# A change to a kernel

A Trainium2 kernel in Tile for eight cores. Each change is traced through the code before it is run; then its result is given, and at the end why.

## The inputs

From the reference program:

~~~python
kernel_name = 'mk_hybrid_d1_jaxref_r8_eeeca3'
~~~

The reference program's inputs, by name, type and shape, before any split over the cores:

~~~text
L0_attn_a_x: bfloat16 [4, 1024, 128]
L0_attn_a_wq: bfloat16 [128, 128]
L0_attn_a_aq: bfloat16 [16, 128]
L0_attn_a_bq: bfloat16 [128, 16]
L0_attn_a_wk: bfloat16 [128, 128]
L0_attn_a_ak: bfloat16 [16, 128]
L0_attn_a_bk: bfloat16 [128, 16]
L0_attn_a_wv: bfloat16 [128, 128]
L0_attn_a_av: bfloat16 [16, 128]
L0_attn_a_bv: bfloat16 [128, 16]
L0_attn_a_wo: bfloat16 [128, 128]
L0_attn_a_ao: bfloat16 [16, 128]
L0_attn_a_bo: bfloat16 [128, 16]
L0_attn_b_Wq: bfloat16 [128, 128]
L0_attn_b_bq: bfloat16 [128]
L0_attn_b_Wkd: bfloat16 [128, 64]
L0_attn_b_bkd: bfloat16 [64]
L0_attn_b_Wku: bfloat16 [32, 256]
L0_attn_b_bku: bfloat16 [256]
L0_attn_b_Wo: bfloat16 [128, 128]
L0_attn_b_bo: bfloat16 [128]
L0_ffn_router_w: bfloat16 [8, 128]
L0_ffn_w1: bfloat16 [8, 512, 128]
L0_ffn_w2: bfloat16 [8, 128, 512]
~~~

## The kernel

This version passes the check below.

~~~python
import math
import ml_dtypes
import numpy as np
import concourse.bass as bass
from concourse import mybir
BF = mybir.dt.bfloat16
F32 = mybir.dt.float32
U32 = mybir.dt.uint32
ACT = mybir.ActivationFunctionType
ALU = mybir.AluOpType
ET = mybir.EngineType
D = 128
H = 16
EPS = 1e-5
SCALE = 1.0 / math.sqrt(8.0)
KB = 1024
def input_shard_spec():
    return {"L0_attn_a_x": (("core_a", "core_b"), None, None)}
class Lane:
    def __init__(self):
        self.q = []
        self.due = 0.0
class Side:
    def __init__(self):
        self.lanes = [Lane(), Lane()]
        self.now = 0.0
    def add(self, gen, lane=0):
        ln = self.lanes[lane]
        if not ln.q:
            ln.due = self.now
        ln.q.append(gen)
    def step(self, lane=0):
        ln = self.lanes[lane]
        while ln.q:
            try:
                ln.due = max(ln.due, self.now) + next(ln.q[0])
                return True
            except StopIteration:
                ln.q.pop(0)
        return False
    def advance(self, dt):
        self.now += dt
        for i, ln in enumerate(self.lanes):
            while ln.q and ln.due <= self.now:
                self.step(i)
    def until(self, cond):
        while not cond():
            a = self.step(0)
            b = self.step(1)
            assert a or b
    def drain(self):
        while self.step(0) or self.step(1):
            pass
def kernel(tc, ins, outs):
    nc = tc.nc
    out = outs[0]
    groups = [list(range(8))]
    bf = ml_dtypes.bfloat16
    eye = np.eye(128, dtype=bf)
    hm = np.zeros((128, 16), np.float32)
    for p in range(128):
        hm[p, p // 8] = 1.0
    kk = np.arange(128)[:, None]
    qq = np.arange(64)[None, :]
    dm = np.stack([(kk <= 2 * qq + p) for p in range(2)]).astype(bf)
    eye_d = nc.inline_tensor(eye, name="eye_c")
    hm_d = nc.inline_tensor(hm, name="hm_c")
    dm_d = nc.inline_tensor(dm, name="dm_c")
    with (
        tc.sbuf_pool(name="cst", bufs=1) as cst,
        tc.sbuf_pool(name="wk", bufs=2) as wk,
        tc.sbuf_pool(name="pp", bufs=1) as pp,
        tc.psum_pool(name="ps", bufs=1) as ps,
    ):
        cnt = {"big": 0, "hp": 0, "y": 0}
        def big():
            i = cnt["big"] % 3
            cnt["big"] += 1
            return ps.tile([128, 1024], F32, name=f"big{i}", offset=i * 4 * KB)
        def hpt():
            i = cnt["hp"] % 2
            cnt["hp"] += 1
            return ps.tile([128, 1024], F32, name=f"hp{i}", offset=i * 4 * KB)
        def yt():
            i = cnt["y"] % 2
            cnt["y"] += 1
            return ps.tile([128, 2, 128], F32, name=f"y{i}", offset=(4 + i) * 2 * KB)
        def acct():
            return ps.tile([128, 2, H, 9], F32, name="acc", offset=12 * KB)
        def misc(shape, dt):
            return ps.tile(shape, dt, name="misc", offset=14 * KB)
        def pro(i, shape, dt):
            return ps.tile(shape, dt, name=f"pro{i}", offset=i * 2 * KB)
        SP, AC, PL = nc.sync, nc.scalar, nc.gpsimd
        xin = ins["L0_attn_a_x"]
        xk = cst.tile([128, 8, D], BF, name="xk")
        xv = xin[0].rearrange("(k p) d -> p k d", p=128)
        ident = cst.tile([128, 128], BF, name="ident")
        a4 = [cst.tile([64, 128], BF, name=f"a4_{i}") for i in range(2)]
        b4 = [cst.tile([128, 2, 32], BF, name=f"b4_{i}") for i in range(2)]
        w4 = cst.tile([128, 4, 128], BF, name="w4")
        hmt = cst.tile([128, 16], F32, name="hmt")
        dmt = cst.tile([128, 64], BF, name="dmt")
        xo = cst.tile([128, 4, D], BF, name="xo")
        warm = cst.tile([128, 512], BF, name="warm")
        names = ["q", "k", "v", "o"]
        for b in b4:
            nc.vector.memset(b[:], 0.0)
        nc.vector.memset(warm[:], 0.0)
        def ld(eng, dst, src):
            eng.dma_start(out=dst, in_=src)
        def ldw(eng, i):
            ld(eng, w4[:, i, :], ins[f"L0_attn_a_w{names[i]}"][:, :])
        def lda(eng, i):
            ld(eng, a4[i // 2][32 * (i % 2) : 32 * (i % 2) + 16, :], ins[f"L0_attn_a_a{names[i]}"][:, :])
        def ldb(eng, i):
            ld(eng, b4[i // 2][:, i % 2, 0:16], ins[f"L0_attn_a_b{names[i]}"][:, :])
        par_pe = nc.tensor.partition_id() % 2
        nc.scalar.preload_act_table_set("natural_log_exp_and_others")
        ld(SP, xk[:, 4:8, :], xv[:, 4:8, :])
        ld(AC, ident[:], eye_d[:, :])
        ldb(PL, 0)
        ldb(PL, 1)
        ldw(SP, 0)
        lda(AC, 0)
        ldw(SP, 1)
        lda(AC, 1)
        ld(SP, hmt[:], hm_d[:, :])
        ld(AC, xk[:, 0:4, :], xv[:, 0:4, :])
        ldb(PL, 2)
        ldb(PL, 3)
        ldw(SP, 2)
        lda(AC, 2)
        par = nc.sync.partition_id() % 2
        ld(SP, dmt[:], dm_d[bass.ds(par, 1), :, :].rearrange("a p f -> p (a f)"))
        ldw(SP, 3)
        lda(SP, 3)
        xov = xin[0].rearrange("(t p a) d -> a p t d", p=128, a=2)
        ld(SP, xo[:], xov[bass.ds(par, 1)].rearrange("a p t d -> (a p) t d"))
        rw = cst.tile([8, 128], BF, name="rw")
        ld(SP, rw[:], ins["L0_ffn_router_w"][:, :])
        w1t = cst.tile([128, 1, 4096], BF, name="w1t")
        w2t = cst.tile([128, 4, 1024], BF, name="w2t")
        nc.sync.dma_start_transpose(out=w1t[:], in_=ins["L0_ffn_w1"][:, :, :].rearrange("e f d -> (e f) d"))
        nc.sync.dma_start_transpose(out=w2t[:], in_=ins["L0_ffn_w2"][:, :, :].rearrange("e d f -> (e d) f"))
        wqb = cst.tile([128, 128], BF, name="wqb")
        ld(SP, wqb[:], ins["L0_attn_b_Wq"][:, :])
        wkd = cst.tile([128, 64], BF, name="wkd")
        ld(SP, wkd[:], ins["L0_attn_b_Wkd"][:, :])
        wku = cst.tile([65, 256], BF, name="wku")
        ld(SP, wku[0:32, :], ins["L0_attn_b_Wku"][:, :])
        ld(SP, wku[32:64, :], ins["L0_attn_b_Wku"][:, :])
        ld(SP, wku[64:65, :], ins["L0_attn_b_bku"][None, :])
        wob = cst.tile([128, 128], BF, name="wob")
        ld(SP, wob[:], ins["L0_attn_b_Wo"][:, :])
        bqb = cst.tile([128, 1], BF, name="bqb")
        ld(SP, bqb[:], ins["L0_attn_b_bq"][:, None])
        bkb = cst.tile([128, 1], BF, name="bkb")
        ld(SP, bkb[:], ins["L0_attn_b_bku"][0:128][:, None])
        bkd = cst.tile([64, 1], BF, name="bkd")
        ld(SP, bkd[:], ins["L0_attn_b_bkd"][:, None])
        bob = cst.tile([1, 128], BF, name="bob")
        ld(SP, bob[:], ins["L0_attn_b_bo"][None, :])
        ones1 = cst.tile([1, 128], BF, name="ones1")
        mhalf = cst.tile([128, 8], F32, name="mhalf")
        econ = cst.tile([128, 2], F32, name="econ")
        iot = cst.tile([128, 8], F32, name="iot")
        bkdf = cst.tile([64, 1], F32, name="bkdf")
        bkbf = cst.tile([128, 1], F32, name="bkbf")
        epst = cst.tile([128, 1], F32, name="epst")
        p0 = [pp.tile([128, 4, 256], BF, name=f"p0_{i}") for i in range(4)]
        p1 = [pp.tile([128, 4, 256], BF, name=f"p1_{i}") for i in range(3)]
        p2 = [pp.tile([128, 8, 128], BF, name=f"p2_{i}") for i in range(2)]
        p3 = [pp.tile([128, 16, 128], BF, name=f"p3_{i}") for i in range(1)]
        va = [cst.tile([128, 8, H, 9], BF, name=f"va{i}") for i in range(2)]
        qm = cst.tile([128, H, 512], BF, name="qm")
        kt = [cst.tile([128, 8, 128], BF, name=f"kt{i}") for i in range(2)]
        xr = [cst.tile([128, 2, D], F32, name=f"xr{i}") for i in range(2)]
        gla = [cst.tile([64, 8, 256], BF, name=f"gla{i}") for i in range(2)]
        gl = [cst.tile([65, 4, 64, 2], BF, name=f"gl{i}") for i in range(2)]
        bT = [cst.tile([64, 128], BF, name=f"bT{i}") for i in range(2)]
        weff = cst.tile([128, 4, 128], BF, name="weff")
        rT = cst.tile([128, 8], BF, name="rT")
        xnT = cst.tile([128, 1024], BF, name="xnT")
        qt = cst.tile([128, 512], BF, name="qt")
        sched = tc.manual_schedule(engines={ET.PE, ET.Activation, ET.DVE, ET.Pool})
        sched.__enter__()
        nc.vector.memset(epst[:], EPS)
        nc.gpsimd.memset(va[0][:, :, :, 8:9], 1.0)
        for t in p1:
            nc.gpsimd.memset(t[:, :, 0:64], 0.0)
        for t in p3:
            nc.gpsimd.memset(t[:, :, 0:64], 0.0)
        def init_late():
            nc.gpsimd.memset(mhalf[:], -0.5)
            nc.gpsimd.memset(econ[:], math.e)
            for e in range(8):
                nc.gpsimd.memset(iot[:, e : e + 1], float(e))
            nc.gpsimd.memset(va[1][:, :, :, 8:9], 1.0)
            for g in gl:
                nc.gpsimd.memset(g[64:65], 1.0)
            nc.gpsimd.memset(ones1[:], 1.0)
            nc.gpsimd.tensor_copy(bkdf[:], bkd[:])
            nc.gpsimd.tensor_copy(bkbf[:], bkb[:])
        lnt = []
        for g in range(2):
            lnt.append((
                cst.tile([128, 4, 6], F32, name=f"sta{g}"), cst.tile([128, 4, 2], F32, name=f"mva{g}"),
                cst.tile([128, 4], F32, name=f"rsa{g}"), cst.tile([128, 4, D], BF, name=f"xna{g}"),
            ))
        def ln_stats(g):
            st, mv, rs, xn = lnt[g]
            for t in range(4):
                nc.vector.bn_stats(st[:, t, :], xk[:, 4 * g + t, :])
                if t:
                    nc.vector.bn_aggr(mv[:, t - 1, :], st[:, t - 1, :])
                yield
            nc.vector.bn_aggr(mv[:, 3, :], st[:, 3, :])
        def ln_rstd(g):
            st, mv, rs, xn = lnt[g]
            nc.scalar.activation(rs[:], mv[:, :, 1], ACT.Ln, bias=epst[:])
            nc.scalar.activation(rs[:], rs[:], ACT.Exp, scale=-0.5)
        def ln_norm(g, t):
            st, mv, rs, xn = lnt[g]
            nc.vector.tensor_scalar(
                xn[:, t, :], xk[:, 4 * g + t, :], mv[:, t, 0:1], rs[:, t : t + 1], op0=ALU.subtract, op1=ALU.mult
            )
        def weights_a(i, pt):
            k = 32 * (i % 2)
            nc.tensor.matmul(pt, lhsT=w4[:, i, :], rhs=ident[:], start=True, stop=False)
            nc.tensor.matmul(
                pt, lhsT=a4[i // 2][k : k + 16, :], rhs=bT[i // 2][k : k + 16, :], start=False, stop=True
            )
        def q_proj(g, pt):
            nc.tensor.matmul(
                pt, lhsT=weff[:, 0, :],
                rhs=xnT[:, 512 * g : 512 * g + 512].rearrange("p (j a) -> p a j", a=2)[
                    :, bass.ds(par_pe, 1), :
                ].rearrange("p a j -> p (a j)"),
                start=True, stop=True,
            )
        def mask_q(src, h0, h1, half):
            for h in range(h0, h1):
                nc.vector.tensor_scalar(
                    qm[:, h, 256 * half : 256 * half + 256], src, hmt[:, h : h + 1], None, op0=ALU.mult
                )
        def mask_pool(src, h0, h1, half):
            nc.gpsimd.tensor_tensor(
                qm[:, h0:h1, 256 * half : 256 * half + 256],
                src.unsqueeze(1).to_broadcast([128, h1 - h0, 256]),
                hmt[:, h0:h1].unsqueeze(2).to_broadcast([128, h1 - h0, 256]), op=ALU.mult,
            )
        def v_proj(g, pt):
            for k in range(4):
                nc.tensor.matmul(
                    pt[:, k, :], lhsT=xnT[:, 128 * (4 * g + k) : 128 * (4 * g + k) + 128], rhs=weff[:, 2, :],
                    start=True, stop=True,
                )
        def b_t(i, pt):
            nc.tensor.matmul(pt, lhsT=b4[i][:].rearrange("p a b -> p (a b)"), rhs=ident[:], start=True, stop=True)
        wm = pro(6, [128, 512], F32)
        def warmup(n):
            for i in range(n):
                nc.tensor.matmul(wm[:, 0:128], lhsT=warm[:, 0:128], rhs=warm[:, 0:128], start=True, stop=True)
        warmup(28)
        list(ln_stats(1))
        ln_rstd(1)
        bps = pro(0, [64, 128], F32)
        b_t(0, bps[:])
        nc.scalar.mul(bT[0][:], bps[:], 1.0 / 16.0)
        wps = [pro(i, [128, 128], F32) for i in (1, 2, 3)]
        for i in range(2):
            weights_a(i, wps[i][:])
        nc.scalar.copy(weff[:, 0, :], wps[0][:])
        nc.scalar.copy(weff[:, 1, :], wps[1][:])
        tp = pro(4, [128, 4, 128], BF)
        for t in range(4):
            ln_norm(1, t)
            nc.tensor.transpose(tp[:, t, :], lnt[1][3][:, t, :], ident[:])
        ls0 = ln_stats(0)
        next(ls0)
        next(ls0)
        nc.vector.tensor_copy(xnT[:, 512:1024], tp[:].rearrange("p n f -> p (n f)"))
        bps = pro(0, [64, 128], F32)
        b_t(1, bps[:])
        nc.scalar.mul(bT[1][:], bps[:], 1.0 / 16.0)
        warmup(4)
        qp = pro(5, [128, 256], F32)
        q_proj(1, qp[:])
        kp = misc([128, 512], F32)
        nc.tensor.matmul(kp[:], lhsT=weff[:, 1, :], rhs=xnT[:, 512:1024], start=True, stop=True)
        weights_a(2, wps[2][:])
        next(ls0)
        nc.vector.tensor_copy(qt[:, 256:512], qp[:])
        nc.scalar.copy(kt[0][:, 4:8, :].rearrange("p k s -> p (k s)"), kp[:])
        nc.scalar.copy(weff[:, 2, :], wps[2][:])
        list(ls0)
        ln_rstd(0)
        warmup(6)
        mask_pool(qt[:, 256:512], 12, 16, 1)
        done = set()
        def start_v():
            vp = misc([128, 4, 128], F32)
            v_proj(1, vp)
            nc.scalar.copy(va[0][:, 4:8, :, 0:8], vp[:].rearrange("p k (h d) -> p k h d", h=H))
        def startup2():
            yield 0.6
            tp = misc([128, 4, 128], BF)
            for t in range(0, 4, 2):
                ln_norm(0, t)
                ln_norm(0, t + 1)
                yield 0.8
            for t in range(4):
                nc.tensor.transpose(tp[:, t, :], lnt[0][3][:, t, :], ident[:])
            yield 0.5
            nc.vector.tensor_copy(xnT[:, 0:512], tp[:].rearrange("p n f -> p (n f)"))
            yield 0.7
            kp = misc([128, 512], F32)
            nc.tensor.matmul(kp[:], lhsT=weff[:, 1, :], rhs=xnT[:, 0:512], start=True, stop=True)
            yield 0.5
            nc.vector.tensor_copy(kt[0][:, 0:4, :].rearrange("p k s -> p (k s)"), kp[:])
            yield 0.5
            vp = misc([128, 4, 128], F32)
            v_proj(0, vp)
            yield 0.5
            nc.vector.tensor_copy(va[0][:, 0:4, :, 0:8], vp[:].rearrange("p k (h d) -> p k h d", h=H))
            done.add("kv0")
            yield 0.6
            qp = misc([128, 256], F32)
            q_proj(0, qp[:])
            yield 0.6
            nc.vector.tensor_copy(qt[:, 0:256], qp[:])
            for h in range(4, 16, 4):
                mask_pool(qt[:, 0:256], h, h + 4, 0)
            init_late()
            for h in range(0, 4, 2):
                yield 0.6
                mask_q(qt[:, 0:256], h, h + 2, 0)
            done.add("q0")
            yield 0.6
            wps = misc([128, 128], F32)
            weights_a(3, wps[:])
            yield 0.6
            nc.vector.tensor_copy(weff[:, 3, :], wps[:])
            yield 0.6
            rps = misc([128, 8], F32)
            nc.tensor.matmul(rps[:], lhsT=rw[:], rhs=ident[0:8, 0:8], start=True, stop=True)
            yield 0.6
            nc.vector.tensor_copy(rT[:], rps[:])
            yield 0.6
        pc = [0, 0, 0, 0]
        def diag_units(half):
            u = []
            for r in range(4):
                nh = (4, 4, 8, 16)[r]
                for g in range(16 // nh):
                    u.append((half, 4 * half + r, r, range(nh * g, nh * g + nh)))
            return u
        def full_units():
            return [(1, kb, None, range(4 * g, 4 * g + 4)) for g in range(4) for kb in range(4)]
        def fill(pt, n):
            for i in range(n):
                nc.tensor.matmul(pt[:, 0:128], lhsT=warm[:, 0:128], rhs=warm[:, 0:128], start=True, stop=True)
        def attention(ktt, vat, side, after, before):
            units = diag_units(1) + full_units() + diag_units(0)
            n_u = len(units)
            sps, pts, accs = {}, {}, {}
            def views(u, sp):
                half, kb, r, heads = u
                nh = len(heads)
                if r == 1:
                    v = sp[:].rearrange("p (b f) -> p b f", b=2)[:, :, 0:384].rearrange("p b (j n) -> p b j n", j=2)
                    return v, (lambda j: v[:, j // 2, j % 2, :])
                v = sp[:].rearrange("p (j n) -> p j n", j=nh)
                return v, (lambda j: v[:, j, :])
            def scores(i):
                half, kb, r, heads = units[i]
                n = 256 if r is None else 256 - 64 * r
                before(i, units[i])
                sp = sps[i] = big()
                _, sv = views(units[i], sp)
                hi = 256 * half + 256
                for j, h in enumerate(heads):
                    nc.tensor.matmul(sv(j), lhsT=ktt[:, kb, :], rhs=qm[:, h, hi - n : hi], start=True, stop=True)
            def softexp(i):
                half, kb, r, heads = units[i]
                nh = len(heads)
                sp = sps.pop(i)
                v, _ = views(units[i], sp)
                ty = r or 0
                pool = (p0, p1, p2, p3)[ty]
                pt = pts[i] = pool[pc[ty] % len(pool)]
                pc[ty] += 1
                if ty == 1:
                    o = pt[:, :, 64:256].rearrange("p (b j) n -> p b j n", b=2)
                    dg = pt[:, :, 64:128]
                elif ty == 3:
                    o = pt[:, :, 64:128]
                    dg = o
                else:
                    o = pt[:]
                    dg = pt[:, :, 0:64]
                nc.scalar.activation(o, v, ACT.Exp, scale=SCALE)
                if r is not None:
                    nc.vector.tensor_tensor(
                        dg, dg, dmt[:].unsqueeze(1).to_broadcast([128, nh, 64]), op=ALU.mult
                    )
            def av(i):
                half, kb, r, heads = units[i]
                pt = pts.pop(i)
                last = i + 1 == n_u or units[i + 1][0] != half
                first = half not in accs
                if first:
                    accs[half] = acct()
                acc = accs[half]
                for j, h in enumerate(heads):
                    if (r or 0) < 2:
                        blocks = [(0, pt[:, j, 0:128]), (1, pt[:, j, 128:256])]
                    else:
                        blocks = [(1, pt[:, j, :])]
                    for t, ap in blocks:
                        nc.tensor.matmul(
                            acc[:, t, h, :], lhsT=ap, rhs=vat[:, kb, h, :],
                            start=first, stop=last, skip_group_check=True,
                        )
                        first = False
                if last:
                    after(half, acc)
            scores(0)
            scores(1)
            for i in range(n_u):
                dt = 0.24 if units[i][2] == 1 else 0.3
                softexp(i)
                side.advance(dt)
                if i + 2 < n_u:
                    scores(i + 2)
                side.advance(dt)
                if i >= 1:
                    av(i - 1)
                if i == n_u - 2:
                    fill(big(), 14)
                side.advance(dt)
            av(n_u - 1)
        def post_attn(half, acc, wo_ap, res, bias):
            rc = wk.tile([128, 2, H, 1], F32, name="rc")
            nc.vector.reciprocal(rc[:], acc[:, :, :, 8:9])
            cx = wk.tile([128, 2, H, 8], BF, name="cx")
            nc.vector.tensor_tensor(
                cx[:], acc[:, :, :, 0:8], rc[:].to_broadcast([128, 2, H, 8]), op=ALU.mult
            )
            def rest():
                yield 0.9
                tp = misc([128, 2, 128], BF)
                for t in range(2):
                    nc.tensor.transpose(tp[:, t, :], cx[:, t].rearrange("p h d -> p (h d)"), ident[:])
                yield 0.4
                cT = wk.tile([128, 2, 128], BF, name="cT")
                nc.vector.tensor_copy(cT[:], tp[:])
                yield 0.4
                yp = misc([128, 2, 128], F32)
                for t in range(2):
                    if bias is not None:
                        nc.tensor.matmul(yp[:, t, :], lhsT=ones1[:], rhs=bias, start=True, stop=False)
                    nc.tensor.matmul(yp[:, t, :], lhsT=cT[:, t, :], rhs=wo_ap, start=bias is None, stop=True)
                yield 0.4
                nc.vector.tensor_tensor(xr[half][:], yp[:], res, op=ALU.add)
                yield 0.5
            return rest()
        def ln_T(xt, dst, tag):
            st = wk.tile([128, 2, 6], F32, name=f"st{tag}")
            mv = wk.tile([128, 2, 2], F32, name=f"mv{tag}")
            rs = wk.tile([128, 2], F32, name=f"rs{tag}")
            xn = wk.tile([128, 2, D], BF, name=f"xn{tag}")
            for t in range(2):
                nc.vector.bn_stats(st[:, t, :], xt[:, t, :])
            for t in range(2):
                nc.vector.bn_aggr(mv[:, t, :], st[:, t, :])
            nc.vector.tensor_scalar(rs[:], mv[:, :, 1], EPS, None, op0=ALU.add)
            nc.gpsimd.tensor_tensor(rs[:], rs[:], mhalf[:, 0:2], op=ALU.pow)
            yield 2.0
            for t in range(2):
                nc.vector.tensor_scalar(
                    xn[:, t, :], xt[:, t, :], mv[:, t, 0:1], rs[:, t : t + 1], op0=ALU.subtract, op1=ALU.mult
                )
            yield 0.75
            tp = misc([128, 2, 128], BF)
            for t in range(2):
                nc.tensor.transpose(tp[:, t, :], xn[:, t, :], ident[:])
            yield 0.4
            nc.vector.tensor_copy(dst, tp[:].rearrange("p n f -> p (n f)"))
            yield 0.4
        def pre_moe(half, box):
            xT = wk.tile([128, 256], BF, name="xT")
            comb = wk.tile([128, 2, 8], F32, name="comb")
            yield from ln_T(xr[half], xT[:], "m")
            box.append((xT,))
            lp = misc([128, 2, 8], F32)
            for t in range(2):
                nc.tensor.matmul(lp[:, t, :], lhsT=xT[:, 128 * t : 128 * t + 128], rhs=rT[:], start=True, stop=True)
            yield 0.35
            mx = wk.tile([128, 2, 8], F32, name="mx")
            ix = wk.tile([128, 2, 8], U32, name="ix")
            dd = wk.tile([128, 2], F32, name="dd")
            ed = wk.tile([128, 2], F32, name="ed")
            for t in range(2):
                nc.vector.max(mx[:, t, :], lp[:, t, :])
            nc.vector.tensor_tensor(dd[:], mx[:, :, 1], mx[:, :, 0], op=ALU.subtract)
            nc.gpsimd.tensor_tensor(ed[:], econ[:], dd[:], op=ALU.pow)
            for t in range(2):
                nc.vector.max_index(ix[:, t, :], mx[:, t, :], lp[:, t, :])
            side.add(gates(mx, ix, ed, comb, box), 1)
            yield 0.1
        def gates(mx, ix, ed, comb, box):
            yield 0.7
            ixf = wk.tile([128, 2, 8], F32, name="ixf")
            nc.vector.tensor_copy(ixf[:], ix[:])
            o1 = wk.tile([128, 2, 8], F32, name="o1")
            oh = wk.tile([128, 2, 8], F32, name="oh")
            ib = iot[:].unsqueeze(1).to_broadcast([128, 2, 8])
            nc.vector.tensor_tensor(o1[:], ib, ixf[:, :, 0:1].to_broadcast([128, 2, 8]), op=ALU.is_equal)
            nc.vector.tensor_tensor(oh[:], ib, ixf[:, :, 1:2].to_broadcast([128, 2, 8]), op=ALU.is_equal)
            yield 0.5
            g = wk.tile([128, 2, 2], F32, name="g")
            nc.vector.tensor_tensor(oh[:], oh[:], ed[:].unsqueeze(2).to_broadcast([128, 2, 8]), op=ALU.mult)
            nc.vector.tensor_scalar(g[:, :, 1], ed[:], 1.0, None, op0=ALU.add)
            nc.vector.tensor_tensor(o1[:], o1[:], oh[:], op=ALU.add)
            nc.vector.reciprocal(g[:, :, 0], g[:, :, 1])
            yield 0.4
            nc.vector.tensor_tensor(comb[:], o1[:], g[:, :, 0:1].to_broadcast([128, 2, 8]), op=ALU.mult)
            box.append(comb)
            yield 0.2
        def moe(boxes, side, at_half, last=None):
            hps, hts = {}, {}
            def mm1(g):
                half, e = 1 - g // 8, g % 8
                hp = hps[g] = hpt()
                side.until(lambda: boxes[half])
                for c in range(4):
                    nc.tensor.matmul(
                        hp[:, 256 * c : 256 * c + 256], lhsT=w1t[:, 0, 512 * e + 128 * c : 512 * e + 128 * c + 128],
                        rhs=boxes[half][0][0][:], start=True, stop=True,
                    )
            def mm2(g):
                half, e = 1 - g // 8, g % 8
                hT = hts.pop(g)
                y = yt()
                for t in range(2):
                    if t:
                        side.advance(0.2)
                    for c in range(4):
                        nc.tensor.matmul(
                            y[:, t, :], lhsT=hT[:, c, 128 * t : 128 * t + 128], rhs=w2t[:, c, 128 * e : 128 * e + 128],
                            start=(c == 0), stop=(c == 3),
                        )
                side.until(lambda: len(boxes[half]) > 1)
                comb = boxes[half][1]
                for t in range(2):
                    dst = last[half][t][:] if last is not None and e == 7 else xr[half][:, t, :]
                    nc.vector.scalar_tensor_tensor(
                        dst, y[:, t, :], comb[:, t, e : e + 1], xr[half][:, t, :], op0=ALU.mult, op1=ALU.add
                    )
                if g == 7:
                    at_half()
            mm1(0)
            mm1(1)
            fill(yt().rearrange("p a b -> p (a b)"), 4)
            for g in range(16):
                hp = hps.pop(g)
                hT = hts[g] = wk.tile([128, 4, 256], BF, name="hT", bufs=3)
                nc.scalar.activation(hT[:], hp[:].rearrange("p (c n) -> p c n", c=4), ACT.Gelu)
                side.advance(0.2)
                if g + 2 < 16:
                    mm1(g + 2)
                side.advance(0.4)
                mm2(g)
                side.advance(0.2)
        pair_v = nc.vector.partition_id() // 2
        side = Side()
        state = {"masks": 0, "kv": 0}
        def latent(half):
            x3T = wk.tile([128, 256], BF, name="x3T")
            yield from ln_T(xr[half], x3T[:], "b")
            lp = misc([64, 256], F32)
            nc.tensor.matmul(lp[:], lhsT=wkd[:], rhs=x3T[:], start=True, stop=True)
            yield 0.35
            gm = wk.tile([64, 256], BF, name="gm")
            qtb = wk.tile([128, 256], BF, name="qtb")
            def exchange():
                nc.scalar.activation(gm[:], lp[:], ACT.Gelu, bias=bkdf[:])
                cm = tc.collective(replica_groups=groups, shared_outs=[gla[half][:]], sems=1)
                cc = cm.__enter__()
                (recv,) = cc.sems
                n = cc.remote_dma_broadcast_einops(gla[half][:], gm[:], remote_sem=recv, repeat="R p f -> S p R f")
                cc.wait_inc(recv, n, acquire=[gla[half][:]])
                cm.__exit__(None, None, None)
            def kv():
                nc.vector.tensor_copy(
                    gl[half][0:64].rearrange("p k s a -> p a k s"),
                    gla[half][:].rearrange("p (c a) (k s) -> p c a k s", a=2, s=64)[
                        :, bass.ds(pair_v, 1)
                    ].rearrange("p c a k s -> p (c a) k s"),
                )
                yield 0.5
                kps = misc([128, 512], F32)
                nc.tensor.matmul(
                    kps[:], lhsT=wku[0:64, 0:128], rhs=gl[half][0:64].rearrange("p k s a -> p (k s a)"),
                    start=True, stop=True,
                )
                yield 0.4
                dst = kt[1][:, 4 * half : 4 * half + 4, :].rearrange("p k s -> p (k s)")
                if half:
                    nc.scalar.activation(dst, kps[:], ACT.Identity, bias=bkbf[:])
                else:
                    nc.vector.tensor_scalar(dst, kps[:], bkbf[:, 0:1], None, op0=ALU.add)
                yield 0.8
                vps = misc([128, 4, 128], F32)
                for k in range(4):
                    nc.tensor.matmul(
                        vps[:, k, :], lhsT=gl[half][:, k].rearrange("p s a -> p (s a)"), rhs=wku[:, 128:256],
                        start=True, stop=True,
                    )
                yield 0.5
                nc.vector.tensor_copy(
                    va[1][:, 4 * half : 4 * half + 4, :, 0:8], vps[:].rearrange("p k (h d) -> p k h d", h=H)
                )
                state["kv"] += 1
                yield 0.6
            def queries():
                qps = misc([128, 256], F32)
                nc.tensor.matmul(qps[:], lhsT=wqb[:], rhs=x3T[:], start=True, stop=True)
                yield 0.4
                nc.vector.tensor_scalar(qtb[:], qps[:], bqb[:, 0:1], None, op0=ALU.add)
                mask_pool(qtb[:], 12, 16, half)
                side.add(masks(half, qtb), 1)
                yield 0.1
            exchange()
            if half:
                yield 0.3
                yield from queries()
                yield 1.8
                yield from kv()
            else:
                yield 2.9
                yield from kv()
                yield from queries()
        def masks(half, qtb):
            for h in range(0, 12, 2):
                yield 0.4
                mask_q(qtb[:], h, h + 2, half)
                state["masks"] += 2
        om = [[cst.tile([128, 128], BF, name=f"om{i}{t}") for t in range(2)] for i in range(2)]
        ob = [[cst.tile([128, 8, 128], BF, name=f"ob{i}{t}") for t in range(2)] for i in range(2)]
        ov = out.rearrange("c (t p a) d -> t p c (a d)", p=128, a=2)
        def output(half):
            cm = tc.collective(replica_groups=groups, shared_outs=[ob[half][t][:] for t in range(2)], sems=2)
            cc = cm.__enter__()
            for t in range(2):
                n = cc.remote_dma_broadcast_einops(
                    ob[half][t][:], om[half][t][:], remote_sem=cc.sems[t], repeat="R p f -> S p R f"
                )
            for t in range(2):
                cc.wait_inc(cc.sems[t], n, acquire=[ob[half][t][:]])
            cm.__exit__(None, None, None)
            yield 0.5
            for t in range(2):
                eng = nc.scalar if half == 0 and t else nc.sync
                eng.dma_start(
                    out=ov[2 * half + t], in_=ob[half][t][:].rearrange("p (c a) d -> p c (a d)", a=2)
                )
            yield 0.5
        side.add(startup2())
        boxes = [[], []]
        def after_a(half, acc):
            side.add(post_attn(half, acc, weff[:, 3, :], xo[:, 2 * half : 2 * half + 2, :], None))
            side.add(pre_moe(half, boxes[half]))
        def before_a(i, unit):
            half, kb, r, heads = unit
            if i < 3:
                mask_q(qt[:, 256:512], 4 * i, 4 * i + 4, 1)
            if i == 2:
                start_v()
            if half == 1 and r is None:
                side.until(lambda: "kv0" in done)
            if half == 0:
                side.until(lambda: "q0" in done)
        attention(kt[0], va[0], side, after_a, before_a)
        moe(boxes, side, lambda: side.add(latent(1)))
        side.until(lambda: state["masks"] >= 4)
        side.add(latent(0))
        boxes = [[], []]
        def after_b(half, acc):
            side.add(post_attn(half, acc, wob[:], xr[half][:], bob[:]))
            side.add(pre_moe(half, boxes[half]))
        def before_b(i, unit):
            half, kb, r, heads = unit
            side.until(lambda: state["masks"] >= 12 * (1 - half) + min(heads[-1] + 1, 12))
            if half == 1 and r is None:
                side.until(lambda: state["kv"] == 2)
        attention(kt[1], va[1], side, after_b, before_b)
        moe(boxes, side, lambda: side.add(output(1)), om)
        side.drain()
        side.add(output(0))
        side.drain()
        sched.__exit__(None, None, None)
~~~

## The check

Each version is built for the chip and then run in the instruction-level simulator with its race detector on. The run must end, and the outputs must be finite and agree with the reference within bounds. A version can fail by a data race, a semaphore race, a deadlock, NaN or inf, wrong values, a read of memory that it has not written, or a refusal by the build. The simulator fills memory that was never written with NaN and refuses most reads of bytes that still belong to an earlier tile. Tile gives a tile its slot at its first write; tiles of one tag take their slots in the order in which the code first writes them, while other ready work may be reordered; a deadlock over slots is found when the kernel is built.

## Change 1, to the kernel above

~~~diff
--- before.py
+++ after.py
@@ -82,7 +82,7 @@
             cnt["hp"] += 1
             return ps.tile([128, 1024], F32, name=f"hp{i}", offset=i * 4 * KB)
         def yt():
-            i = cnt["y"] % 2
+            i = cnt["y"] % 3
             cnt["y"] += 1
             return ps.tile([128, 2, 128], F32, name=f"y{i}", offset=(4 + i) * 2 * KB)
         def acct():
@@ -530,7 +530,7 @@
             box.append(comb)
             yield 0.2
         def moe(boxes, side, at_half, last=None):
-            hps, hts = {}, {}
+            hps, hts, ys = {}, {}, {}
             def mm1(g):
                 half, e = 1 - g // 8, g % 8
                 hp = hps[g] = hpt()
@@ -543,7 +543,7 @@
             def mm2(g):
                 half, e = 1 - g // 8, g % 8
                 hT = hts.pop(g)
-                y = yt()
+                y = ys[g] = yt()
                 for t in range(2):
                     if t:
                         side.advance(0.2)
@@ -552,6 +552,9 @@
                             y[:, t, :], lhsT=hT[:, c, 128 * t : 128 * t + 128], rhs=w2t[:, c, 128 * e : 128 * e + 128],
                             start=(c == 0), stop=(c == 3),
                         )
+            def combine(g):
+                half, e = 1 - g // 8, g % 8
+                y = ys.pop(g)
                 side.until(lambda: len(boxes[half]) > 1)
                 comb = boxes[half][1]
                 for t in range(2):
@@ -571,9 +574,15 @@
                 side.advance(0.2)
                 if g + 2 < 16:
                     mm1(g + 2)
-                side.advance(0.4)
+                side.advance(0.3)
+                if g:
+                    combine(g - 1)
+                side.advance(0.1)
                 mm2(g)
                 side.advance(0.2)
+            if last is None:
+                nc.scalar.preload_act_table_set("exp_and_others")
+            combine(15)
         pair_v = nc.vector.partition_id() // 2
         side = Side()
         state = {"masks": 0, "kv": 0}
@@ -637,7 +646,7 @@
             if half:
                 yield 0.3
                 yield from queries()
-                yield 1.8
+                yield 1.2
                 yield from kv()
             else:
                 yield 2.9
@@ -694,8 +703,7 @@
         def before_b(i, unit):
             half, kb, r, heads = unit
             side.until(lambda: state["masks"] >= 12 * (1 - half) + min(heads[-1] + 1, 12))
-            if half == 1 and r is None:
-                side.until(lambda: state["kv"] == 2)
+            side.until(lambda: state["kv"] >= (2 if half == 0 or r is None else 1))
         attention(kt[1], va[1], side, after_b, before_b)
         moe(boxes, side, lambda: side.add(output(1)), om)
         side.drain()
~~~

### Trace

1. The diff in order.
 (a) `yt` cycles over three tiles. `y2` sits at offset (4+2)*2 KB = 12 KB.
 (b) `moe` gains a dict `ys`.
 (c) `mm2(g)` stores its tile in `ys[g]`.
 (d) The `scalar_tensor_tensor` pair and `at_half` move into `combine(g)`.
 (e) The loop calls `combine(g - 1)` before `mm2(g)`. After the loop come an activation-table preload (first moe only) and `combine(15)`.
 (f) A yield in `latent(1)` drops from 1.8 to 1.2.
 (g) `before_b` waits on `state["kv"]` for every unit: 1 for half-1 diagonal units, 2 for the rest.

2. PSUM map. `big0..2` cover 0-12 KB and `hp0..1` cover 0-8 KB. `y0` starts at 8 KB, `y1` at 10 KB and `y2` at 12 KB. `acc` is at 12 KB and `misc` at 14 KB. Each y is 2*128*4 = 1024 bytes, so `y2` ends at 13 KB and stays inside one 2 KiB bank, out of reach of `misc`. The new overlap is `y2` with `acc` (2*16*9*4 = 1152 bytes).

3. Can `y2` overwrite an `acc` still being read? `acc` is read only by `nc.vector.reciprocal(rc[:], acc[:, :, :, 8:9])` and the `cx` multiply. Both stand in the body of `post_attn`, outside the generator `rest()`, and `after(half, acc)` calls it directly. So both reads are written before `attention` returns.
 In the first moe the fill takes count 0 (`y0`), `mm2(0)` takes `y1` and `mm2(1)` takes `y2`, well after those reads. That moe uses 17 tiles, and 17 % 3 = 2, so the second moe's `fill(yt()...)` writes `y2` directly after attention b. The tensor engine then waits for the vector reads of half 0's `acc`. Those reads wait only on work written earlier, such as the `av` matmuls, so no cycle arises. Tile draws the address dependency, as it must for `big2` against `y0` and `y1` and for `pro6` against `acc`, which are differently named tiles over shared bytes.

4. The reverse direction: attention b's first `acc` after the first moe. `mm2(13)` uses count 14, 14 % 3 = 2, so it is the last writer of `y2`. `combine(13)` reads it in iteration 14, before attention b starts. `mm2(15)` uses count 16, which is `y1`, overlapped by `big2`; `combine(15)` is written before any `big()` of attention b. The Trainium skill's PSUM page says a first matmul clears the written-bits of the whole bank on the quadrants it writes. `acc` does that once per half with M = 128, and no y group is open in the bank then, so no partial sum is lost.

5. Rotation of y under the delay. At g = 0 there is no combine and `mm2(0)` fills `y1`. At g = 1, `combine(0)` reads `y1`, then `mm2(1)` writes `y2`. At g = 8, `combine(7)` reads count 8 (`y2`), then `mm2(8)` writes `y0`. At g = 15, `combine(14)` reads `y0`, then `mm2(15)` writes `y1`, and `combine(15)` reads that. At most one filled tile awaits its combine when the next is written, so a slot wait has its release earlier in program order. Neighbouring tiles occupy different banks, so the vector read of one and the matmul writes of the next do not collide.

6. Indices in `combine`. It recomputes `half, e` from its own g. `combine(7)` gives half 1, e 7 and `combine(8)` gives half 0, e 0. `comb` comes from `boxes[half][1]`, behind the `until` that moved with it. That wait can progress: `pre_moe` appends the xT tuple, then adds `gates` to lane 1, which appends `comb`. The second moe's `last[half][t]` is chosen at e == 7, in `combine(7)` and `combine(15)`.

7. Does anything read `xr` or `om` before the delayed update? `at_half()` runs after both updates inside `combine(7)`, so `latent(1)` and `output(1)` are added after those writes. `latent(0)` is added after `moe` returns, hence after `combine(15)`, and `output(0)` comes later still. `xr[0]` is first updated in `combine(8)`, whose `until` has already driven `post_attn(0)` and the `ln_T` that reads `xr[0]`.

8. `wk` tags with two slots. `comb` number 3 (half 1, moe b) reuses number 1, last read in `combine(7)` of moe a. Number 4 reuses number 2, last read in `combine(15)` of moe a. Both reads precede the new writes. `hT` is still popped in `mm2`, so its three slots see the old order.

9. Preload. `"exp_and_others"` is a set name the Trainium skill's ScalarE page lists. Does the Gelu of `latent(0)`'s `exchange()`, issued afterwards, then use a wrong table? That page says a back-end pass puts a load before each activation needing one. The kernel itself relies on this: it preloads the Ln/Exp set at the top and then issues Gelu in moe with no explicit load. The preload costs extra switches at worst. It touches no tile, so it adds no data dependency.

10. The shorter yield. Lane times only place instructions in program order. `kv()` for half 1 still follows `exchange()`, whose `wait_inc(..., acquire=[gla[half][:]])` orders the vector copy of `gla[1]`. If data is late, the vector queue blocks longer. Every core has written its broadcast before that copy, so no core waits on one held behind its own copy. `misc` moves from `lp` to `qps` to `kps` with each reader written before the next writer.

11. `before_b`. Half-1 diagonal units read `kt[1]` blocks 4..7 and need kv of half 1. `latent(1)` is queued in lane 0 ahead of `latent(0)`, so the first increment is half 1's, made after the `va[1]` copy. Full units need kb 0..3 and wait for 2. Half-0 units wait for 2 as well as masks. `latent(0)` is queued before `attention`, so `until` always has a step to take and its assert holds. The condition is stricter than before for diagonal units and equal for full ones.

12. No fault followed from these steps. The riskiest access is `y2` over `acc` in bank 6, especially the fill opening the second moe. It is closed by `post_attn` writing its `acc` reads before `attention` returns, with the address dependency behind them. The remaining doubt is the preload inside the manual schedule. The forecast is a pass.

Verdict before the run: it passes the check (chance of passing: 87 in 100).

### Result

The version passed the check.

## Why change 1 passed

A near version read memory that it had not written, or went out of bounds:

~~~text
concourse.bass_interp.WorkerFailure: Worker process crashed during simulation: 1 (exit code 1), 2 (exit code 1), 3 (exit code 1), 4 (exit code 1), 5 (exit code 1), 6 (exit code 1), 7 (exit code 1), 8 (exit code 1)
Worker 1 raised RuntimeError: Attempt to read data for sbuf tensor kt1_188 (id: 49) accessed memory that's uninitialized
(The other workers' errors are in this exception's `raised`, and on stderr.)
~~~

From that version to this one:

~~~diff
--- before.py
+++ after.py
@@ -704,6 +704,5 @@
             half, kb, r, heads = unit
             side.until(lambda: state["masks"] >= 12 * (1 - half) + min(heads[-1] + 1, 12))
-            if half == 1 and r is None:
-                side.until(lambda: state["kv"] == 2)
+            side.until(lambda: state["kv"] >= (2 if half == 0 or r is None else 1))
         attention(kt[1], va[1], side, after_b, before_b)
         moe(boxes, side, lambda: side.add(output(1)), om)
~~~

The easiest place to break is the first group of units in attention b. `diag_units(1)` covers blocks 4 to 7, and `scores(0)` and `scores(1)` both read block 4, `kt[1][:, 4, :]`. The range `kt[1][:, 4:8, :]` is written only inside `kv()` of `latent(1)`, a side generator whose instructions appear when `side` steps it. Tile orders a read behind a write already written in the program; a read placed ahead of its only write finds unwritten bytes.

`side.until(lambda: state["kv"] >= (2 if half == 0 or r is None else 1))` keeps this right. It steps the lanes before the scores of a diagonal half-1 unit until one `kv()` has passed `state["kv"] += 1`, after the `kt[1]` and `va[1]` writes. `latent(1)` is queued before `latent(0)` in the same first-in lane, so that count belongs to half 1.

The near version differs only there: its wait stood under `if half == 1 and r is None`, so diagonal half-1 units waited for masks alone. Its message names `kt1_188` as uninitialized, which fits `kt[1]`; the reading unit is not named, but only a diagonal half-1 unit could read it early: the full units still waited for `state["kv"] == 2`, and the half-0 units come after them. In the original kernel pacing alone protected them: `at_half()` ran in `mm2(7)`, one iteration earlier than `combine(7)`. The rule comes from the code and the message.

On a chip. No chip run of this version is shown, and a pass in the simulator leaves that open.

The trace in hindsight. The forecast was right. Step 11 decided it: it names blocks 4..7, the lane order, and the increment after the `va[1]` copy. Step 2 leaves out `pro6`, which also lies at 12 KB under `y2`, but that warm-up tile is never read. The counts hold on recount: 17 y tiles per moe, `mm2(13)` on `y2`, 1152 bytes for `acc`. Step 11 calls the condition stricter for diagonal units but does not see that the delayed `at_half()` makes the old condition insufficient. Step 12 therefore names `y2` over `acc` as the riskiest access, while the near run broke at `kt[1]`. The pass settles, for the simulator, steps 3 and 4 on `y2` and `acc`.

To carry over. When a change delays the point at which a paced side generator is queued, check for every consumer that an explicit condition, not the pacing, places the producer's writes ahead of the read in program order.
